# Expert-gate broadcast moved from PE selection matmuls to a DRAM round trip, with the layer-2 schedule and the last accumulations rearranged

A Trainium2 kernel in raw Bass, reviewed for correctness before it was run.

## The reference

~~~python
import numpy as np
import jax
import jax.numpy as jnp
def _softmax(x, axis=-1):
    return jax.nn.softmax(x, axis=axis)
def _gelu(x):
    return jax.nn.gelu(x, approximate=True)
def _silu(x):
    return jax.nn.silu(x)
def _sigmoid(x):
    return jax.nn.sigmoid(x)
def _layernorm(x, axis=-1, eps=1e-05):
    m = jnp.mean(x, axis=axis, keepdims=True)
    v = jnp.var(x, axis=axis, keepdims=True)
    return (x - m) / jnp.sqrt(v + eps)
def _scatter_add(tgt, idx, src, axis=0):
    return tgt.at[idx].add(src)
def _segment_sum(src, seg, n):
    return jax.ops.segment_sum(src, seg, n)
kernel_name = 'mk_metaformer_d1_conv_nchw256_r4_3e5cf8'
def setup_inputs(seed: int=0):
    np.random.seed(seed)
    _w = jnp.asarray
    def _rec_inputs():
        import jax
        import jax.numpy as jnp
        _gk = jax.random.key(seed)
        x = -0.0002928 + 1 * jax.random.normal(jax.random.fold_in(_gk, 1), (4, 64, 16, 16), jnp.float32)
        return x
    x = _rec_inputs()
    def _L0_conv_setup():
        import jax, jax.numpy as jnp
        import numpy as np
        B, C, H, W = (4, 64, 16, 16)
        D = 16
        key = jax.random.key(seed)
        ks = jax.random.split(key, 7)
        s_in = 1.0 / np.sqrt(C)
        return {'x': jax.random.normal(ks[0], (B, C, H, W), dtype=jnp.float32), 'wq': jax.random.uniform(ks[1], (D, C), jnp.float32, -s_in, s_in), 'bq': jax.random.uniform(ks[2], (D,), jnp.float32, -s_in, s_in), 'wk': jax.random.uniform(ks[3], (D, C), jnp.float32, -s_in, s_in), 'bk': jax.random.uniform(ks[4], (D,), jnp.float32, -s_in, s_in), 'wv': jax.random.uniform(ks[5], (C, C), jnp.float32, -s_in, s_in), 'bv': jax.random.uniform(ks[6], (C,), jnp.float32, -s_in, s_in)}
    _L0_conv_all = _L0_conv_setup()
    _L0_conv_in = {k: v for k, v in _L0_conv_all.items() if k in ('wq', 'bq', 'wk', 'bk', 'wv', 'bv')}
    del _L0_conv_all
    def _L0_ffn_setup():
        import jax, jax.numpy as jnp
        import numpy as np
        TOP_K = 2
        LN_EPS = 1e-05
        key = jax.random.key(seed)
        ks = jax.random.split(key, 8)
        B, S, D, E, H = (16, 256, 64, 8, 256)
        x = jax.random.normal(ks[0], (B, S, D), dtype=jnp.float32)
        Wr = jax.random.normal(ks[1], (D, E), dtype=jnp.float32) * 0.1
        br = jnp.zeros((E,), dtype=jnp.float32)
        ln_g = jnp.ones((E, D), dtype=jnp.float32)
        ln_b = jnp.zeros((E, D), dtype=jnp.float32)
        W1 = jax.random.normal(ks[2], (E, D, H), dtype=jnp.float32) * (1.0 / np.sqrt(D))
        b1 = jnp.zeros((E, H), dtype=jnp.float32)
        W2 = jax.random.normal(ks[3], (E, H, D), dtype=jnp.float32) * (1.0 / np.sqrt(H))
        b2 = jnp.zeros((E, D), dtype=jnp.float32)
        return {'x': x, 'Wr': Wr, 'br': br, 'ln_g': ln_g, 'ln_b': ln_b, 'W1': W1, 'b1': b1, 'W2': W2, 'b2': b2}
    _L0_ffn_all = _L0_ffn_setup()
    _L0_ffn_in = {k: v for k, v in _L0_ffn_all.items() if k in ('Wr', 'br', 'ln_g', 'ln_b', 'W1', 'b1', 'W2', 'b2')}
    del _L0_ffn_all
    return {'x': x, 'L0_conv_wq': _L0_conv_in['wq'], 'L0_conv_bq': _L0_conv_in['bq'], 'L0_conv_wk': _L0_conv_in['wk'], 'L0_conv_bk': _L0_conv_in['bk'], 'L0_conv_wv': _L0_conv_in['wv'], 'L0_conv_bv': _L0_conv_in['bv'], 'L0_ffn_Wr': _L0_ffn_in['Wr'], 'L0_ffn_br': _L0_ffn_in['br'], 'L0_ffn_ln_g': _L0_ffn_in['ln_g'], 'L0_ffn_ln_b': _L0_ffn_in['ln_b'], 'L0_ffn_W1': _L0_ffn_in['W1'], 'L0_ffn_b1': _L0_ffn_in['b1'], 'L0_ffn_W2': _L0_ffn_in['W2'], 'L0_ffn_b2': _L0_ffn_in['b2']}
def reference(x, L0_conv_wq, L0_conv_bq, L0_conv_wk, L0_conv_bk, L0_conv_wv, L0_conv_bv, L0_ffn_Wr, L0_ffn_br, L0_ffn_ln_g, L0_ffn_ln_b, L0_ffn_W1, L0_ffn_b1, L0_ffn_W2, L0_ffn_b2):
    import jax
    import jax.numpy as jnp
    def _L0_conv_ref(x, wq, bq, wk, bk, wv, bv):
        import jax, jax.numpy as jnp
        import numpy as np
        B, C, H, W = (4, 64, 16, 16)
        D = 16
        b, c, h, w = x.shape
        xf = x.reshape(b, c, h * w)
        q = jnp.einsum('dc,bcn->bnd', wq, xf) + bq
        k = jnp.einsum('dc,bcn->bdn', wk, xf) + bk[:, None]
        v = jnp.einsum('oc,bcn->bon', wv, xf) + bv[:, None]
        attn = jax.nn.softmax(jnp.einsum('bnd,bdm->bnm', q, k), axis=-1)
        out = jnp.einsum('bcm,bnm->bcn', v, attn)
        return out.reshape(b, c, h, w)
    def _L0_ffn_ref(x, Wr, br, ln_g, ln_b, W1, b1, W2, b2):
        import jax, jax.numpy as jnp
        import numpy as np
        TOP_K = 2
        LN_EPS = 1e-05
        B, S, D = x.shape
        N = B * S
        xt = x.reshape(N, D)
        logits = xt @ Wr + br
        probs = jax.nn.softmax(logits, axis=-1)
        top_p, top_idx = jax.lax.top_k(probs, TOP_K)
        weights = top_p / top_p.sum(axis=-1, keepdims=True)
        mu = xt.mean(axis=-1, keepdims=True)
        var = ((xt - mu) ** 2).mean(axis=-1, keepdims=True)
        xn = (xt - mu) * jax.lax.rsqrt(var + LN_EPS)
        xe = xn[None, :, :] * ln_g[:, None, :] + ln_b[:, None, :]
        h = jax.nn.gelu(jnp.einsum('end,edh->enh', xe, W1) + b1[:, None, :], approximate=False)
        y = jnp.einsum('enh,ehd->end', h, W2) + b2[:, None, :]
        y_tok = jnp.transpose(y, (1, 0, 2))
        sel = jnp.take_along_axis(y_tok, top_idx[:, :, None], axis=1)
        out = (weights[:, :, None] * sel).sum(axis=1)
        return out.reshape(B, S, D)
    def _gn(v, G=32, eps=1e-05):
        B_, C_, H_, W_ = v.shape
        g = v.reshape(B_, G, C_ // G, H_, W_)
        m = jnp.mean(g, axis=(2, 3, 4), keepdims=True)
        s = jnp.var(g, axis=(2, 3, 4), keepdims=True)
        return ((g - m) / jnp.sqrt(s + eps)).reshape(v.shape)
    def _ln_c(v, eps=1e-06):
        m = jnp.mean(v, axis=1, keepdims=True)
        s = jnp.var(v, axis=1, keepdims=True)
        return (v - m) / jnp.sqrt(s + eps)
    def _ln_t(v, eps=1e-05):
        m = jnp.mean(v, axis=-1, keepdims=True)
        s = jnp.var(v, axis=-1, keepdims=True)
        return (v - m) / jnp.sqrt(s + eps)
    def _to_tokens(v):
        B_, C_, H_, W_ = v.shape
        return v.reshape(B_, C_, H_ * W_).transpose(0, 2, 1)
    def _from_tokens(t, like):
        B_, C_, H_, W_ = like.shape
        return t.transpose(0, 2, 1).reshape(B_, C_, H_, W_)
    x = x + _L0_conv_ref(_ln_c(x), L0_conv_wq, L0_conv_bq, L0_conv_wk, L0_conv_bk, L0_conv_wv, L0_conv_bv)
    t = _to_tokens(x)
    t = t + _L0_ffn_ref(_ln_t(t), L0_ffn_Wr, L0_ffn_br, L0_ffn_ln_g, L0_ffn_ln_b, L0_ffn_W1, L0_ffn_b1, L0_ffn_W2, L0_ffn_b2)
    x = _from_tokens(t, x)
    return x
_drawn_inputs = setup_inputs
def setup_inputs(seed=0):
    import zlib
    import numpy as np
    out = dict(_drawn_inputs(seed))
    spreads = {'L0_ffn_br': (0.0, 0.1),
     'L0_ffn_ln_g': (1.0, 0.2),
     'L0_ffn_ln_b': (0.0, 0.1),
     'L0_ffn_b1': (0.0, 0.1),
     'L0_ffn_b2': (0.0, 0.1)}
    factors = {}
    for name, (base, spread) in spreads.items():
        noise = np.random.default_rng([zlib.crc32(name.encode()), seed]).standard_normal(out[name].shape)
        drawn = base * np.exp(spread * noise) if base else spread * noise
        out[name] = jnp.asarray(drawn.astype(out[name].dtype))
    for name, factor in factors.items():
        out[name] = (out[name] * factor).astype(out[name].dtype)
    return out
~~~

## The kernel before

This version passed the check below.

Parts that the change does not touch are left out, as marked.

~~~python
from contextlib import ExitStack
import concourse.bass as bass
from concourse import mybir
F32 = mybir.dt.float32
F16 = mybir.dt.float16
U32 = mybir.dt.uint32
ALU = mybir.AluOpType
ACT = mybir.ActivationFunctionType
AX_X = mybir.AxisListType.X
P = 128
IMAGES, C, PIX = 4, 64, 256
D = 16
E, HID = 8, 256
HALVES = 2
IMG = IMAGES // HALVES
TOK = IMG * PIX
TILES = TOK // P
PT = PIX // P
J = HID // P
UNITS = E * J
PAIRS = E // 2
STEPS = HALVES * PAIRS
DB = 32
QK = 3 * DB
EPS_C, EPS_T = 1e-6, 1e-5
SG = 2.0 ** 10
SB = 2.0 ** 8
KG = 2 * E
WARM = 8
RING = 16
A_WQ, A_WK, A_WV, A_WR, A_BV, A_BQ, A_BK, A_END = 0, QK, 2 * QK, 2 * QK + C, 2 * QK + C + E, \
    2 * QK + 2 * C + E, 2 * QK + 2 * C + E + 1, 2 * QK + 2 * C + E + 2
F_G, F_B, F_B1, F_BR, F_END = 0, E, 2 * E, 2 * E + UNITS, 3 * E + UNITS
def slot(t):
    return IMG * (t % PT) + t // PT
def build_block(nc, x, attn_w, ffn_w, w1, w2, b2, out):
    with ExitStack() as ctx:
        def sb(name, shape, dt=F32):
            return ctx.enter_context(nc.sbuf_tensor(name, shape, dt))
        def sem(name):
            return ctx.enter_context(nc.semaphore(name))
        banks = ctx.enter_context(nc.psum_tensor("banks", [P, 8, 512], F32))
        ps_x1 = banks[:, 0, 0:P]
        ps_q = [banks[0:C, 1 + k, 0:P] for k in range(2)]
        ps_k = [banks[C:P, 1 + k, 0:PIX] for k in range(2)]
        ps_qk = [banks[:, 1 + k, 0:PIX] for k in range(2)]
        ps_V = [banks[:, 1 + k, 0:P] for k in range(2)]
        ps_S = [banks[:, 4 + PT * k:4 + PT * k + PT, 0:PIX] for k in range(2)]
        ps_PT = [banks[:, 4 + PT * k:4 + PT * k + PT, 0:PIX] for k in range(2)]
        ps_O = banks[:, 3, 0:P].rearrange("p (t c) -> p t c", t=PT)
        ps_x2 = banks[:, 0, 0:P]
        ps_L = [banks[:, 3 * h, 0:TILES * E] for h in range(HALVES)]
        ps_gates = [banks[:, 5 - 2 * h, :] for h in range(HALVES)]
        ps_z = [banks[:, k:k + PT, :] for k in (1, 6)]
        ps_y = [banks[:, 4, :], banks[:, 0, :]]
        ps_G = banks[:, 5, :]
        ps_b2 = banks[:, 3, 0:PAIRS]
        ps_out = banks[:, 3, 0:TILES * C].rearrange("p (t c) -> p t c", t=TILES)
        ps_end = [banks[:, k, 0:IMG * C].rearrange("p (t c) -> p t c", t=IMG) for k in (3, 1)]
        X = sb("X", [P, IMAGES * PT, C])
        WQK = sb("WQK", [P, PT, P])
        WV = sb("WV", [P, PT, C])
        WR = sb("WR", [P, PT, E])
        BV = sb("BV", [P, C])
        BQK = sb("BQK", [P, 2])
        PF = sb("PF", [P, F_END])
        LB = sb("LB", [P, E])
        B2F = sb("B2F", [PAIRS, 2 * C])
        B2T = sb("B2T", [P, PAIRS])
        W1F = sb("W1F", [P, E, J, P])
        W2F = sb("W2F", [P, UNITS, C])
        ident = sb("ident", [P, P])
        identh = sb("identh", [P, P], F16)
        fold = sb("fold", [P, C])
        sel = sb("sel", [P, E, C], F16)
        zeros = sb("zeros", [P, TOK], F16)
        iota = sb("iota", [P, E])
        half = sb("half", [P, 2, PT])
        warm = sb("warm", [1, 1])
        def both(name, shape, dt=F32):
            return [sb(f"{name}{h}", shape, dt) for h in range(HALVES)]
        st = both("st", [P, TILES, 6])
        mv = both("mv", [P, TILES, 2])
# ... lines 84 to 87 left out
        QS = both("QS", [C, IMG, P])
        KS = both("KS", [C, TILES, P])
        XV = both("XV", [P, TILES, C])
        V = both("V", [P, TILES, C])
# ... lines 92 to 94 left out
        PR = both("PR", [P, TILES, PIX])
        PTS = both("PTS", [P, IMG, PT, PIX])
        T = both("T", [P, TILES, C])
# ... lines 98 to 102 left out
        XF = both("XF", [P, IMG, P])
        XE = both("XE", [P, E, PIX])
        inv2 = both("inv2", [P, TILES])
        ratio = both("ratio", [P, TILES])
        LS = both("LS", [P, TILES, E])
        LG = both("LG", [P, TILES, E])
# ... lines 109 to 111 left out
        gap = both("gap", [P, TILES])
        th = both("th", [P, TILES])
        wab = both("wab", [P, 2, TILES])
        hot = both("hot", [P, 2, TILES, E])
        part = both("part", [P, 2, TILES, E])
        gate = both("gate", [P, TILES, E])
        gcut = both("gcut", [P, TILES, P], F16)
        gateT = both("gateT", [P, TOK], F16)
        H = sb("H", [P, RING, TOK])
        GS = both("GS", [P, TOK])
        gated = both("gated", [P, TOK])
        acc = both("acc", [P, TOK])
        last_sum = sb("last_sum", [P, PIX])
        res = both("res", [P, TILES, C])
        x_in = [sem(f"x_in{k}") for k in range(3)]
        w_clear = sem("w_clear")
# ... lines 128 to 136 left out
        w2_in = sem("w2_in")
        out_done = sem("out_done")
        zeros_ready = sem("zeros_ready")
        half_ready = sem("half_ready")
        ident_clear = sem("ident_clear")
        ident_ready = sem("ident_ready")
        identh_ready = sem("identh_ready")
        fold_ready = sem("fold_ready")
        sel_step = sem("sel_step")
        sel_ready = sem("sel_ready")
        iota_ready = sem("iota_ready")
        gcut_clear = sem("gcut_clear")
        b2_ps = sem("b2_ps")
        b2_ready = sem("b2_ready")
        st_ready = sem("st_ready")
        mv_ready = sem("mv_ready")
        var1_ready = sem("var1_ready")
        rs1_ready = sem("rs1_ready")
# ... lines 155 to 183 left out
        ratio_ready = sem("ratio_ready")
        scaled_ready = sem("scaled_ready")
        logits_ready = sem("logits_ready")
        top_ready = sem("top_ready")
        gap_ready = sem("gap_ready")
        topi_ready = sem("topi_ready")
        topf_ready = sem("topf_ready")
        hot_ready = sem("hot_ready")
        th_ready = sem("th_ready")
        wab_ready = sem("wab_ready")
        part_ready = sem("part_ready")
        gate_ready = sem("gate_ready")
        gcut_hi = sem("gcut_hi")
        gcut_ready = sem("gcut_ready")
        gates_ps = sem("gates_ps")
        gateT_ready = sem("gateT_ready")
        z_ready = sem("z_ready")
        h_ready = sem("h_ready")
        G_ps = sem("G_ps")
        gs_ready = sem("gs_ready")
        y_ps = sem("y_ps")
        gated_ready = sem("gated_ready")
        acc_ready = sem("acc_ready")
        last_ready = sem("last_ready")
        out_ps = sem("out_ps")
        res_ready = sem("res_ready")
        block = ctx.enter_context(nc.Block())
        @block.sync
        def _(sp):
            sp.dma_start(X[:, 0:PT, :], x[:, 0:PT, :]).then_inc(x_in[0], 16)
            sp.dma_start(X[:, PT:TILES, :], x[:, PT:TILES, :]).then_inc(x_in[1], 16)
            sp.wait_ge(w_clear, 1)
            for k in range(PT):
                rows = slice(C * k, C * k + C)
                sp.dma_start(WQK[rows, 0, DB * k:DB * k + DB], attn_w[rows, A_WQ:A_WQ + DB]).then_inc(wqk_in, 16)
            sp.dma_start(X[:, TILES:2 * TILES, :], x[:, TILES:2 * TILES, :]).then_inc(x_in[2], 16)
            for k in range(PT):
                rows = slice(C * k, C * k + C)
                sp.dma_start(WV[rows, k, :], attn_w[rows, A_WV:A_WV + C]).then_inc(wv_in, 16)
            sp.dma_start(BV[:, :], attn_w[:, A_BV:A_BV + C]).then_inc(bv_in, 16)
            sp.dma_start(W1F[:, 0:2, :, :], w1[:, 0:2, :, :]).then_inc(w1_in[0], 16)
            sp.dma_start(PF[:, :], ffn_w).then_inc(ffn_in, 16)
            for k in range(2):
                sp.dma_start(LB[C * k:C * k + C, :], ffn_w[0:C, F_B:F_B + E]).then_inc(lb_in, 16)
            sp.dma_start(W1F[:, 2:E, :, :], w1[:, 2:E, :, :]).then_inc(w1_in[1], 16)
            for k in range(PT):
                rows = slice(C * k, C * k + C)
                sp.dma_start(WR[rows, k, :], attn_w[rows, A_WR:A_WR + E]).then_inc(wr_in, 16)
            sp.dma_start(W2F[:, :, :], w2).then_inc(w2_in, 16)
            sp.dma_start(B2F[:, :], b2[0, :, :].rearrange("(p k) c -> p (k c)", k=2)).then_inc(b2_in, 16)
            for n in range(0, TILES, PT):
                sp.wait_ge(res_ready, n // PT + 1)
                sp.dma_start(out[:, n:n + PT, :], res[0][:, n:n + PT, :]).then_inc(out_done, 16)
            for k in range(PT):
                sp.wait_ge(res_ready, IMG + k + 1)
                sp.dma_start(out[:, TILES + k:2 * TILES:PT, :], res[1][:, k:TILES:PT, :]).then_inc(out_done, 16)
            sp.wait_ge(out_done, 16 * 2 * HALVES)
        @block.gpsimd
        def _(pool):
            def first_pow(i):
                h, im = i // IMG, slice(PT * (i % IMG), PT * (i % IMG) + PT)
                pool.wait_ge(half_ready, 1)
                pool.wait_ge(var1_ready, i + 1)
                nc.gpsimd.tensor_tensor(rs1[h][:, im], base1[h][:, im], half[:, 0, :], ALU.pow)\
                    .then_inc(rs1_ready, 1)
            def second_pow(i):
                h, im = i // IMG, slice(PT * (i % IMG), PT * (i % IMG) + PT)
                pool.wait_ge(var2_ready, i + 1)
                nc.gpsimd.tensor_tensor(rs2[h][:, :, im], base2[h][:, :, im], half[:, :, :], ALU.pow)\
                    .then_inc(rs2_ready, 1)
            def add_bias(h):
                pool.wait_ge(x_in[1 if h == 0 else 2], 16)
                if h == 0:
                    pool.wait_ge(x_in[0], 16)
                pool.wait_ge(bv_in, 16)
                nc.gpsimd.tensor_tensor(XV[h][:, :, :], X[:, TILES * h:TILES * h + TILES, :],
                                        BV[:, :].unsqueeze(1).broadcast_to([P, TILES, C]),
                                        ALU.add).then_inc(xv_ready, 1)
            def stretch(h, e):
                pool.wait_ge(ffn_in, 16)
                pool.wait_ge(lb_in, 32)
                pool.wait_ge(XF_ready, IMG * (h + 1))
                nc.gpsimd.tensor_scalar(XE[h][:, e, :], XF[h][:, :, :].rearrange("p i n -> p (i n)"),
                                        PF[:, F_G + e:F_G + e + 1], LB[:, e:e + 1],
                                        ALU.mult, ALU.add).then_inc(xe_ready, 1)
            def select_rows():
                nc.gpsimd.memset(sel[:, :, :], 0.0).then_inc(sel_step, 1)
                for k in range(2):
                    pool.wait_ge(sel_step, k + 1)
                    last = nc.gpsimd.affine_select(out=sel[:, :, :], in_=sel[:, :, :], compare_op=ALU.not_equal,
                                                   fill=1.0 / SG, base=-E * k, pattern=[[-1, E], [0, C]],
                                                   channel_multiplier=1)
                    last.then_inc(sel_step if k == 0 else sel_ready, 1)
            def add_up(s):
                h, p = s // PAIRS, s % PAIRS
                pool.wait_ge(gated_ready, s + 1)
                if p > 1:
                    pool.wait_ge(acc_ready, (PAIRS - 1) * h + p - 1)
                nc.gpsimd.tensor_tensor(acc[h][:, :], acc[h][:, :], gated[s % 2][:, :], ALU.add)\
                    .then_inc(acc_ready, 1)
            nc.gpsimd.memset(zeros[:, :], 0.0).then_inc(zeros_ready, 1)
            nc.gpsimd.memset(half[:, :, :], -0.5).then_inc(half_ready, 1)
            nc.gpsimd.memset(ident[:, :], 0.0).then_inc(ident_clear, 1)
            pool.wait_ge(ident_clear, 1)
            nc.gpsimd.affine_select(out=ident[:, :], in_=ident[:, :], compare_op=ALU.not_equal, fill=1.0,
                                    base=0, pattern=[[-1, P]], channel_multiplier=1).then_inc(ident_ready, 1)
            for h in range(HALVES):
                nc.gpsimd.memset(gcut[h][:, :, :], 0.0).then_inc(gcut_clear, 1)
            first_pow(0)
            first_pow(1)
            pool.wait_ge(ident_ready, 1)
            nc.gpsimd.tensor_copy(identh[:, :], ident[:, :]).then_inc(identh_ready, 1)
            nc.gpsimd.tensor_tensor(fold[:, :], ident[:, 0:C], ident[:, C:P], ALU.add).then_inc(fold_ready, 1)
            for e in range(E):
                last = nc.gpsimd.memset(iota[:, e:e + 1], float(e))
            last.then_inc(iota_ready, 1)
            add_bias(0)
            first_pow(2)
            first_pow(3)
            add_bias(1)
            second_pow(0)
            second_pow(1)
            select_rows()
            for e in range(1, 8):
                stretch(0, e)
            second_pow(2)
            second_pow(3)
            for e in range(0, 8):
                stretch(1, e)
# ... lines 313 to 318 left out
        def _(act):
            def turn_x1(i):
                act.wait_ge(x1_ps, i + 1)
                nc.scalar.copy(X1T[i // IMG][:, i % IMG, :], ps_x1).then_inc(X1T_ready, 1)
            def queries(i):
                act.wait_ge(bqk_in, 32)
# ... lines 325 to 327 left out
            def values(i):
                n = PT * (i % IMG)
                act.wait_ge(V_ps, i + 1)
                nc.scalar.copy(V[i // IMG][:, n:n + PT, :], ps_V[i % 2].rearrange("p (t c) -> p t c", t=PT))\
                    .then_inc(V_ready, 1)
            def exps(i):
# ... lines 334 to 340 left out
            def probs(i):
                act.wait_ge(PT_ps, i + 1)
                nc.scalar.copy(PTS[i // IMG][:, i % IMG, 0, :], ps_PT[i % 2][:, 0, :]).then_inc(PT_even, 1)
            def stretch_first(i):
                act.wait_ge(ffn_in, 16)
# ... lines 346 to 349 left out
            def turn_x2(i):
                act.wait_ge(x2_ps, i + 1)
                nc.scalar.copy(XF[i // IMG][:, i % IMG, :], ps_x2).then_inc(XF_ready, 1)
            def gelu_table():
                act.wait_ge(half_ready, 1)
                nc.scalar.activation(warm[:, :], half[0:1, 0, 0:1], ACT.Gelu)
            def tanh(h):
                act.wait_ge(gap_ready, h + 1)
                nc.scalar.activation(th[h][:, :], gap[h][:, :], ACT.Tanh, scale=0.5).then_inc(th_ready, 1)
            def turn_gates(h):
                act.wait_ge(gates_ps, h + 1)
                nc.scalar.copy(gateT[h][:, :], ps_gates[h]).then_inc(gateT_ready, 1)
            def gelu(g):
                u, r, j = g % UNITS, g % RING, g % J
                act.wait_ge(z_ready, PT * J * (g // J + 1))
                if g >= RING:
                    act.wait_ge(y_ps, 2 * ((g - RING) // (2 * J) + 1))
                nc.scalar.activation(H[:, r, :].rearrange("p (t n) -> p t n", t=PT),
                                     ps_z[g // J % 2][:, :, PIX * j:PIX * j + PIX], ACT.Gelu,
                                     bias=PF[:, F_B1 + u:F_B1 + u + 1]).then_inc(h_ready, 1)
            nc.scalar.activation(warm[:, :], nc.const_aps.tensor(0.0, [1, 1], F32), ACT.Exp)
            act.wait_ge(w_clear, 1)
            for k in range(PT):
                rows = slice(C * k, C * k + C)
                act.dma_start(WQK[rows, k, C:P], attn_w[rows, A_WK:A_WK + C]).then_inc(wqk_in, 16)
            for k in range(PT):
# ... lines 376 to 420 left out
        def _(dve):
# ... lines 422 to 445 left out
            def keys(i):
# ... lines 447 to 449 left out
                nc.vector.tensor_scalar(KS[i // IMG][:, n:n + PT, :].rearrange("p t n -> p (t n)"), ps_k[i % 2],
                                        BQK[C:P, 1:2], None, ALU.add).then_inc(k_ready, 1)
            def peaks(i):
                im = slice(PT * (i % IMG), PT * (i % IMG) + PT)
# ... lines 454 to 499 left out
            def route(h, stage):
# ... lines 501 to 507 left out
                elif stage == 2:
                    dve.wait_ge(L_ps, h + 1)
                    dve.wait_ge(ratio_ready, h + 1)
                    nc.vector.tensor_tensor(LS[h][:, :, :], ps_L[h].rearrange("p (t e) -> p t e", t=TILES),
                                            ratio[h][:, :].unsqueeze(2).broadcast_to([P, TILES, E]), ALU.mult)\
                        .then_inc(scaled_ready, 1)
                elif stage == 3:
                    dve.wait_ge(scaled_ready, h + 1)
                    nc.vector.tensor_tensor(LG[h][:, :, :], LS[h][:, :, :],
                                            PF[:, F_BR:F_BR + E].unsqueeze(1).broadcast_to([P, TILES, E]),
                                            ALU.add).then_inc(logits_ready, 1)
                elif stage == 4:
                    dve.wait_ge(logits_ready, h + 1)
                    for t in range(TILES):
                        last = nc.vector.max(top[h][:, t, :], LG[h][:, t, :])
                    last.then_inc(top_ready, 1)
                elif stage == 5:
                    dve.wait_ge(top_ready, h + 1)
                    nc.vector.tensor_tensor(gap[h][:, :], top[h][:, :, 0], top[h][:, :, 1], ALU.subtract)\
                        .then_inc(gap_ready, 1)
                    for t in range(TILES):
                        last = nc.vector.max_index(topi[h][:, t, :], top[h][:, t, :], LG[h][:, t, :])
                    last.then_inc(topi_ready, 1)
                elif stage == 6:
                    dve.wait_ge(topi_ready, h + 1)
                    nc.vector.tensor_copy(topf[h][:, :, :], topi[h][:, :, 0:2]).then_inc(topf_ready, 1)
                elif stage == 7:
                    dve.wait_ge(iota_ready, 1)
                    dve.wait_ge(topf_ready, h + 1)
# ... lines 537 to 539 left out
                                                       topf[h][:, :, k:k + 1].broadcast_to([P, TILES, E]),
                                                       ALU.is_equal)
                    last.then_inc(hot_ready, 1)
                elif stage == 8:
                    dve.wait_ge(th_ready, h + 1)
                    for k in range(2):
                        last = nc.vector.tensor_scalar(wab[h][:, k, :], th[h][:, :], (0.5 - k) * SG, 0.5 * SG,
                                                       ALU.mult, ALU.add)
                    last.then_inc(wab_ready, 1)
                elif stage == 9:
                    dve.wait_ge(wab_ready, h + 1)
                    dve.wait_ge(hot_ready, h + 1)
                    for k in range(2):
                        last = nc.vector.tensor_tensor(part[h][:, k, :, :], hot[h][:, k, :, :],
                                                       wab[h][:, k, :].unsqueeze(2).broadcast_to([P, TILES, E]),
                                                       ALU.mult)
                    last.then_inc(part_ready, 1)
                elif stage == 10:
                    dve.wait_ge(part_ready, h + 1)
                    nc.vector.tensor_tensor(gate[h][:, :, :], part[h][:, 0, :, :], part[h][:, 1, :, :],
                                            ALU.add).then_inc(gate_ready, 1)
                elif stage == 11:
                    dve.wait_ge(gate_ready, h + 1)
                    dve.wait_ge(gcut_clear, h + 1)
                    nc.vector.tensor_copy(gcut[h][:, :, 0:E], gate[h][:, :, :]).then_inc(gcut_hi, 1)
                elif stage == 12:
                    dve.wait_ge(gcut_hi, h + 1)
                    nc.vector.tensor_tensor(gcut[h][:, :, E:KG], gate[h][:, :, :], gcut[h][:, :, 0:E],
                                            ALU.subtract).then_inc(gcut_ready, 1)
            def keep_gates(s):
                dve.wait_ge(G_ps, 2 * (s + 1))
                if s > 1:
                    dve.wait_ge(gated_ready, s - 1)
                nc.vector.tensor_copy(GS[s % 2][:, :], ps_G).then_inc(gs_ready, 1)
            def weigh(s):
                h, p = s // PAIRS, s % PAIRS
                dve.wait_ge(y_ps, 2 * (s + 1))
                dve.wait_ge(gs_ready, s + 1)
                if s == 0:
                    dve.wait_ge(b2_ready, 1)
                if p > 0 and s > 2:
                    dve.wait_ge(acc_ready, (PAIRS - 1) * ((s - 2) // PAIRS) + max((s - 2) % PAIRS, 0))
                dst = acc[h] if p == 0 else gated[s % 2]
                cuts = 2 if s == STEPS - 1 else 1
                for k in range(cuts):
                    cols = slice(TOK // cuts * k, TOK // cuts * (k + 1))
                    nc.vector.scalar_tensor_tensor(out=dst[:, cols], in0=ps_y[s % 2][:, cols], scalar=B2T[:, p:p + 1],
                                                   in1=GS[s % 2][:, cols], op0=ALU.add, op1=ALU.mult)\
                        .then_inc(gated_ready, 1)
            def add_last():
                dve.wait_ge(gated_ready, STEPS + 1)
                dve.wait_ge(acc_ready, 2 * PAIRS - 3)
                nc.vector.tensor_tensor(last_sum[:, :], gated[1][:, PIX:TOK], acc[1][:, PIX:TOK], ALU.add)\
                    .then_inc(last_ready, 1)
            def turn_b2():
                dve.wait_ge(b2_ps, 1)
                nc.vector.tensor_copy(B2T[:, :], ps_b2).then_inc(b2_ready, 1)
            def finish(h):
                if h == 0:
                    dve.wait_ge(out_ps, 1)
                    for n in range(0, TILES, PT):
                        nc.vector.tensor_tensor(res[0][:, n:n + PT, :], ps_out[:, n:n + PT, :],
                                                T[0][:, n:n + PT, :], ALU.add).then_inc(res_ready, 1)
                else:
                    for k in range(PT):
                        dve.wait_ge(out_ps, 2 + k)
                        nc.vector.tensor_tensor(res[1][:, k:TILES:PT, :], ps_end[k], T[1][:, k:TILES:PT, :], ALU.add)\
                            .then_inc(res_ready, 1)
            nc.vector.memset(WQK[:, :, :], 0.0)
# ... lines 609 to 647 left out
            second_norm(1)
            route(0, 0)
            peaks(3)
            route(0, 1)
            invert_sums(2)
            probs(2)
            for stage in range(2, 6):
                route(0, stage)
            probs(3)
            route(0, 6)
            invert_sums(3)
            route(0, 7)
            route(0, 8)
            sum_tokens(2)
            route(0, 9)
            second_stats(2)
            route(0, 10)
            second_moments(2)
            route(0, 11)
            second_variance(2)
            route(0, 12)
            sum_tokens(3)
            second_stats(3)
            second_moments(3)
            second_norm(2)
            second_variance(3)
            route(1, 0)
            second_norm(3)
            for stage in range(1, 7):
                route(1, stage)
            route(1, 8)
            route(1, 7)
            for stage in range(9, 13):
                route(1, stage)
            keep_gates(0)
            weigh(0)
            keep_gates(1)
            weigh(1)
            keep_gates(2)
            weigh(2)
            keep_gates(3)
            weigh(3)
            keep_gates(4)
            weigh(4)
            keep_gates(5)
            weigh(5)
            keep_gates(6)
            weigh(6)
            keep_gates(7)
            finish(0)
            weigh(7)
            add_last()
            finish(1)
        @block.tensor
        def _(pe):
            def keep_warm(bank, n):
                for _ in range(n):
                    nc.tensor.matmul(banks[:, bank, :], zeros[:, 0:P], zeros[:, :], start=True, stop=True)
            def turn_x1(i):
                n = PT * (i % IMG)
                pe.wait_ge(x1_ready, i + 1)
                if i > 0:
                    pe.wait_ge(X1T_ready, i)
                nc.tensor.transpose(ps_x1, X1[i // IMG][:, n:n + PT, :].rearrange("p t c -> p (t c)"),
                                    ident[:, :]).then_inc(x1_ps, 1)
            def queries_keys(i):
                pe.wait_ge(wqk_in, 64)
# ... lines 715 to 717 left out
                for t in range(PT):
                    last = nc.tensor.matmul(ps_qk[i % 2][:, P * t:P * t + P], WQK[:, t, :],
                                            X1T[i // IMG][:, i % IMG, :], start=True, stop=True)
                last.then_inc(qk_ps, 1)
            def values(i):
                pe.wait_ge(wv_in, 32)
                pe.wait_ge(q_ready, i + 1)
                pe.wait_ge(k_ready, i + 1)
                nc.tensor.matmul(ps_V[i % 2], X1T[i // IMG][:, i % IMG, :], WV[:, :, :].rearrange("p t c -> p (t c)"),
                                 start=True, stop=True).then_inc(V_ps, 1)
            def scores(i):
                n = PT * (i % IMG)
# ... lines 730 to 734 left out
                for t in range(PT):
                    rows = slice(DB * t, DB * t + DB)
                    nc.tensor.matmul(ps_S[i % 2][:, t, :], QS[i // IMG][rows, i % IMG, :],
                                     KS[i // IMG][rows, n:n + PT, :].rearrange("p t n -> p (t n)"),
                                     start=True, stop=True).then_inc(S_ps, 1)
            def turn_probs(i):
                pe.wait_ge(prob_ready, i + 1)
# ... lines 742 to 760 left out
            def turn_x2(i):
                n = PT * (i % IMG)
                pe.wait_ge(x2_ready, i + 1)
                if i == 0:
                    pe.wait_ge(X1T_ready, IMAGES)
                else:
                    pe.wait_ge(XF_ready, i)
                if i == IMG:
                    pe.wait_ge(scaled_ready, 1)
                nc.tensor.transpose(ps_x2, X2[i // IMG][:, n:n + PT, :].rearrange("p t c -> p (t c)"),
                                    ident[:, :]).then_inc(x2_ps, 1)
            def logits(h):
                pe.wait_ge(wr_in, 32)
# ... lines 774 to 776 left out
                for i in range(IMG):
                    last = nc.tensor.matmul(ps_L[h][:, PT * E * i:PT * E * i + PT * E], XF[h][:, i, :],
                                            WR[:, :, :].rearrange("p t e -> p (t e)"), start=True, stop=True)
                last.then_inc(L_ps, 1)
            def layer1(q):
                h, e = q // E, q % E
                pe.wait_ge(w1_in[0 if e < 2 else 1], 16)
                if q == 0:
                    pe.wait_ge(xe_first, IMG)
                else:
                    pe.wait_ge(xe_ready, q)
                if q == 0:
                    pe.wait_ge(V_ready, IMAGES)
                elif q == 1:
                    pe.wait_ge(PT_even, IMAGES)
                    pe.wait_ge(PT_odd, IMAGES)
                if q > 1:
                    pe.wait_ge(h_ready, J * (q - 1))
                for j in range(J):
                    for k in range(PT):
                        rows = slice(C * k, C * k + C)
                        nc.tensor.matmul(ps_z[q % 2][:, k, PIX * j:PIX * j + PIX], W1F[rows, e, j, :],
                                         XE[h][rows, e, :], start=True, stop=True).then_inc(z_ready, 1)
            def turn_gates(h):
                pe.wait_ge(identh_ready, 1)
                pe.wait_ge(gcut_ready, h + 1)
                if h == 0:
                    pe.wait_ge(PT_odd, IMG + 1)
                for t in range(TILES):
                    last = nc.tensor.matmul(ps_gates[h][:, P * slot(t):P * slot(t) + P], gcut[h][:, t, :],
                                            identh[:, :], start=True, stop=True)
                last.then_inc(gates_ps, 1)
            def spread(s):
                h, p = s // PAIRS, s % PAIRS
                pe.wait_ge(sel_ready, 1)
                pe.wait_ge(gateT_ready, h + 1)
                if s > 0:
                    pe.wait_ge(gs_ready, s)
                for k in range(2):
                    nc.tensor.matmul(ps_G[C * k:C * k + C, :], sel[:, 2 * p + k, :], gateT[h][:, :],
                                     start=True, stop=True).then_inc(G_ps, 1)
            def layer2(s):
                p = s % PAIRS
                pe.wait_ge(w2_in, 16)
                if s == 0:
                    pe.wait_ge(PT_even, IMG + 1)
                elif s == 1:
                    pe.wait_ge(XF_ready, IMAGES)
                else:
                    pe.wait_ge(gated_ready, s - 1)
                pe.wait_ge(h_ready, 2 * J * (s + 1))
                for j in range(J):
                    for k in range(2):
                        u = J * (2 * p + k) + j
                        mm = nc.tensor.matmul(ps_y[s % 2][C * k:C * k + C, :], W2F[:, u, :],
                                              H[:, (2 * J * s + J * k + j) % RING, :],
                                              start=(j == 0), stop=(j == J - 1))
                        if j == J - 1:
                            mm.then_inc(y_ps, 1)
            def turn_b2():
                pe.wait_ge(b2_in, 16)
                pe.wait_ge(t_ready, IMG)
                nc.tensor.transpose(ps_b2, B2F[:, :], ident[0:PAIRS, 0:PAIRS]).then_inc(b2_ps, 1)
            def fold_sum():
                pe.wait_ge(fold_ready, 1)
                pe.wait_ge(acc_ready, PAIRS - 1)
                pe.wait_ge(gateT_ready, HALVES)
                for t in range(TILES):
                    last = nc.tensor.matmul(ps_out[:, t, :], acc[0][:, P * slot(t):P * slot(t) + P], fold[:, :],
                                            start=True, stop=True)
                last.then_inc(out_ps, 1)
            def fold_even():
                pe.wait_ge(acc_ready, 2 * PAIRS - 3)
                pe.wait_ge(res_ready, IMG)
                for k in range(IMG):
                    nc.tensor.matmul(ps_end[0][:, k, :], acc[1][:, P * k:P * k + P], fold[:, :],
                                     start=(k == 0), stop=False, skip_group_check=True)
                pe.wait_ge(gated_ready, STEPS)
                for k in range(IMG):
                    last = nc.tensor.matmul(ps_end[0][:, k, :], gated[1][:, P * k:P * k + P], fold[:, :],
                                            start=False, stop=True, skip_group_check=True)
                last.then_inc(out_ps, 1)
            def fold_odd():
                pe.wait_ge(last_ready, 1)
                pe.wait_ge(h_ready, HALVES * UNITS)
                for k in range(IMG):
                    last = nc.tensor.matmul(ps_end[1][:, k, :], last_sum[:, P * k:P * k + P], fold[:, :],
                                            start=True, stop=True)
                last.then_inc(out_ps, 1)
            pe.wait_ge(zeros_ready, 1)
# ... lines 867 to 909 left out
            turn_x2(2)
            layer2(0)
            turn_x2(3)
            layer1(4)
            logits(1)
            layer1(5)
            spread(0)
            layer1(6)
            layer1(7)
            turn_gates(1)
            layer1(8)
            layer2(1)
            spread(1)
            layer1(9)
            spread(2)
            layer1(10)
            layer2(2)
            spread(3)
            layer1(11)
            layer2(3)
            layer1(12)
            layer2(4)
            spread(4)
            layer1(13)
            spread(5)
            layer1(14)
            layer2(5)
            layer1(15)
            layer2(6)
            spread(6)
            fold_sum()
            spread(7)
            layer2(7)
            fold_even()
            fold_odd()
_OUTS = [((P, IMAGES * PT, C), 'float32')]
def laid_out(x, L0_conv_wq, L0_conv_bq, L0_conv_wk, L0_conv_bk, L0_conv_wv, L0_conv_bv, L0_ffn_Wr,
             L0_ffn_br, L0_ffn_ln_g, L0_ffn_ln_b, L0_ffn_W1, L0_ffn_b1, L0_ffn_W2, L0_ffn_b2):
# ... lines 948 to 951 left out
    for top in (0, C):
        rows = slice(top, top + C)
        for b in range(3):
            a[rows, A_WQ + DB * b:A_WQ + DB * b + D] = L0_conv_wq.T
# ... lines 956 to 972 left out
def kernel(**inputs):
# ... lines 974 to 979 left out
    for name, a in laid_out(**{k: _np.asarray(v) for k, v in inputs.items()}).items():
        a = _np.ascontiguousarray(a)
        arrays[f"in_{name}_dram"] = a
        args.append(nc.dram_tensor(f"in_{name}_dram", a.shape, _mybir.dt.from_np(a.dtype), kind="ExternalInput").ap())
    for i, (shape, dtype) in enumerate(_OUTS):
        dt = _mybir.dt.from_np(_np.dtype(dtype))
        args.append(nc.dram_tensor(f"out_{i}_dram", shape, dt, kind="ExternalOutput").ap())
# ... lines 987 to 991 left out
~~~

## The change

The per-token expert gates used to be split into two fp16 parts, transposed, and spread over 64 partitions by selection matmuls and DVE copies. This version transposes the fp32 gates once per half on the PE and stores the eight rows in an internal DRAM tensor. The SP queue then loads each row back as a 64-partition broadcast into one half of its step's own `GS[s]` buffer. That takes `spread` off the PE and `keep_gates` off the DVE, so `layer2` can run earlier, and the last Pool addition is cut in two so the final folds can start sooner.

~~~diff
--- before.py
+++ after.py
@@ -22,11 +22,8 @@
 STEPS = HALVES * PAIRS
 DB = 32
 QK = 3 * DB
 EPS_C, EPS_T = 1e-6, 1e-5
-SG = 2.0 ** 10
-SB = 2.0 ** 8
-KG = 2 * E
 WARM = 8
 RING = 16
 A_WQ, A_WK, A_WV, A_WR, A_BV, A_BQ, A_BK, A_END = 0, QK, 2 * QK, 2 * QK + C, 2 * QK + C + E, \
     2 * QK + 2 * C + E, 2 * QK + 2 * C + E + 1, 2 * QK + 2 * C + E + 2
@@ -38,8 +35,9 @@
         def sb(name, shape, dt=F32):
             return ctx.enter_context(nc.sbuf_tensor(name, shape, dt))
         def sem(name):
             return ctx.enter_context(nc.semaphore(name))
+        gates_kept = nc.dram_tensor("gates_kept", [HALVES, E, TOK], F32, kind="Internal").ap()
         banks = ctx.enter_context(nc.psum_tensor("banks", [P, 8, 512], F32))
         ps_x1 = banks[:, 0, 0:P]
         ps_q = [banks[0:C, 1 + k, 0:P] for k in range(2)]
         ps_k = [banks[C:P, 1 + k, 0:PIX] for k in range(2)]
@@ -49,12 +47,11 @@
         ps_PT = [banks[:, 4 + PT * k:4 + PT * k + PT, 0:PIX] for k in range(2)]
         ps_O = banks[:, 3, 0:P].rearrange("p (t c) -> p t c", t=PT)
         ps_x2 = banks[:, 0, 0:P]
         ps_L = [banks[:, 3 * h, 0:TILES * E] for h in range(HALVES)]
-        ps_gates = [banks[:, 5 - 2 * h, :] for h in range(HALVES)]
+        ps_gates = banks[0:E, 5, :]
         ps_z = [banks[:, k:k + PT, :] for k in (1, 6)]
         ps_y = [banks[:, 4, :], banks[:, 0, :]]
-        ps_G = banks[:, 5, :]
         ps_b2 = banks[:, 3, 0:PAIRS]
         ps_out = banks[:, 3, 0:TILES * C].rearrange("p (t c) -> p t c", t=TILES)
         ps_end = [banks[:, k, 0:IMG * C].rearrange("p (t c) -> p t c", t=IMG) for k in (3, 1)]
         X = sb("X", [P, IMAGES * PT, C])
@@ -69,11 +66,9 @@
         B2T = sb("B2T", [P, PAIRS])
         W1F = sb("W1F", [P, E, J, P])
         W2F = sb("W2F", [P, UNITS, C])
         ident = sb("ident", [P, P])
-        identh = sb("identh", [P, P], F16)
         fold = sb("fold", [P, C])
-        sel = sb("sel", [P, E, C], F16)
         zeros = sb("zeros", [P, TOK], F16)
         iota = sb("iota", [P, E])
         half = sb("half", [P, 2, PT])
         warm = sb("warm", [1, 1])
@@ -114,12 +109,11 @@
         wab = both("wab", [P, 2, TILES])
         hot = both("hot", [P, 2, TILES, E])
         part = both("part", [P, 2, TILES, E])
         gate = both("gate", [P, TILES, E])
-        gcut = both("gcut", [P, TILES, P], F16)
-        gateT = both("gateT", [P, TOK], F16)
+        gateT = both("gateT", [E, TOK])
         H = sb("H", [P, RING, TOK])
-        GS = both("GS", [P, TOK])
+        GS = [sb(f"GS{s}", [P, TOK]) for s in range(STEPS)]
         gated = both("gated", [P, TOK])
         acc = both("acc", [P, TOK])
         last_sum = sb("last_sum", [P, PIX])
         res = both("res", [P, TILES, C])
@@ -139,14 +133,10 @@
         zeros_ready = sem("zeros_ready")
         half_ready = sem("half_ready")
         ident_clear = sem("ident_clear")
         ident_ready = sem("ident_ready")
-        identh_ready = sem("identh_ready")
         fold_ready = sem("fold_ready")
-        sel_step = sem("sel_step")
-        sel_ready = sem("sel_ready")
         iota_ready = sem("iota_ready")
-        gcut_clear = sem("gcut_clear")
         b2_ps = sem("b2_ps")
         b2_ready = sem("b2_ready")
         st_ready = sem("st_ready")
         mv_ready = sem("mv_ready")
@@ -192,17 +182,15 @@
         th_ready = sem("th_ready")
         wab_ready = sem("wab_ready")
         part_ready = sem("part_ready")
         gate_ready = sem("gate_ready")
-        gcut_hi = sem("gcut_hi")
-        gcut_ready = sem("gcut_ready")
         gates_ps = sem("gates_ps")
         gateT_ready = sem("gateT_ready")
         z_ready = sem("z_ready")
         h_ready = sem("h_ready")
-        G_ps = sem("G_ps")
-        gs_ready = sem("gs_ready")
         y_ps = sem("y_ps")
+        gates_in = [sem(f"gates_in{s}") for s in range(STEPS)]
+        gates_out = [sem(f"gates_out{h}") for h in range(HALVES)]
         gated_ready = sem("gated_ready")
         acc_ready = sem("acc_ready")
         last_ready = sem("last_ready")
         out_ps = sem("out_ps")
@@ -230,8 +218,17 @@
                 rows = slice(C * k, C * k + C)
                 sp.dma_start(WR[rows, k, :], attn_w[rows, A_WR:A_WR + E]).then_inc(wr_in, 16)
             sp.dma_start(W2F[:, :, :], w2).then_inc(w2_in, 16)
             sp.dma_start(B2F[:, :], b2[0, :, :].rearrange("(p k) c -> p (k c)", k=2)).then_inc(b2_in, 16)
+            for s in range(STEPS):
+                h, p = s // PAIRS, s % PAIRS
+                if p == 0:
+                    sp.wait_ge(gateT_ready, h + 1)
+                    sp.dma_start(gates_kept[h, :, :], gateT[h][:, :]).then_inc(gates_out[h], 16)
+                    sp.wait_ge(gates_out[h], 16)
+                for k in range(2):
+                    sp.dma_start(GS[s][C * k:C * k + C, :], gates_kept[h, 2 * p + k, :].partition_broadcast(C))\
+                        .then_inc(gates_in[s], 16)
             for n in range(0, TILES, PT):
                 sp.wait_ge(res_ready, n // PT + 1)
                 sp.dma_start(out[:, n:n + PT, :], res[0][:, n:n + PT, :]).then_inc(out_done, 16)
             for k in range(PT):
@@ -265,35 +262,27 @@
                 pool.wait_ge(XF_ready, IMG * (h + 1))
                 nc.gpsimd.tensor_scalar(XE[h][:, e, :], XF[h][:, :, :].rearrange("p i n -> p (i n)"),
                                         PF[:, F_G + e:F_G + e + 1], LB[:, e:e + 1],
                                         ALU.mult, ALU.add).then_inc(xe_ready, 1)
-            def select_rows():
-                nc.gpsimd.memset(sel[:, :, :], 0.0).then_inc(sel_step, 1)
-                for k in range(2):
-                    pool.wait_ge(sel_step, k + 1)
-                    last = nc.gpsimd.affine_select(out=sel[:, :, :], in_=sel[:, :, :], compare_op=ALU.not_equal,
-                                                   fill=1.0 / SG, base=-E * k, pattern=[[-1, E], [0, C]],
-                                                   channel_multiplier=1)
-                    last.then_inc(sel_step if k == 0 else sel_ready, 1)
             def add_up(s):
                 h, p = s // PAIRS, s % PAIRS
                 pool.wait_ge(gated_ready, s + 1)
                 if p > 1:
                     pool.wait_ge(acc_ready, (PAIRS - 1) * h + p - 1)
-                nc.gpsimd.tensor_tensor(acc[h][:, :], acc[h][:, :], gated[s % 2][:, :], ALU.add)\
-                    .then_inc(acc_ready, 1)
+                cuts = 2 if s == STEPS - 2 else 1
+                for k in range(cuts):
+                    cols = slice(TOK // cuts * k, TOK // cuts * (k + 1))
+                    nc.gpsimd.tensor_tensor(acc[h][:, cols], acc[h][:, cols], gated[s % 2][:, cols], ALU.add)\
+                        .then_inc(acc_ready, 1)
             nc.gpsimd.memset(zeros[:, :], 0.0).then_inc(zeros_ready, 1)
             nc.gpsimd.memset(half[:, :, :], -0.5).then_inc(half_ready, 1)
             nc.gpsimd.memset(ident[:, :], 0.0).then_inc(ident_clear, 1)
             pool.wait_ge(ident_clear, 1)
             nc.gpsimd.affine_select(out=ident[:, :], in_=ident[:, :], compare_op=ALU.not_equal, fill=1.0,
                                     base=0, pattern=[[-1, P]], channel_multiplier=1).then_inc(ident_ready, 1)
-            for h in range(HALVES):
-                nc.gpsimd.memset(gcut[h][:, :, :], 0.0).then_inc(gcut_clear, 1)
             first_pow(0)
             first_pow(1)
             pool.wait_ge(ident_ready, 1)
-            nc.gpsimd.tensor_copy(identh[:, :], ident[:, :]).then_inc(identh_ready, 1)
             nc.gpsimd.tensor_tensor(fold[:, :], ident[:, 0:C], ident[:, C:P], ALU.add).then_inc(fold_ready, 1)
             for e in range(E):
                 last = nc.gpsimd.memset(iota[:, e:e + 1], float(e))
             last.then_inc(iota_ready, 1)
@@ -302,9 +291,8 @@
             first_pow(3)
             add_bias(1)
             second_pow(0)
             second_pow(1)
-            select_rows()
             for e in range(1, 8):
                 stretch(0, e)
             second_pow(2)
             second_pow(3)
@@ -357,9 +345,9 @@
                 act.wait_ge(gap_ready, h + 1)
                 nc.scalar.activation(th[h][:, :], gap[h][:, :], ACT.Tanh, scale=0.5).then_inc(th_ready, 1)
             def turn_gates(h):
                 act.wait_ge(gates_ps, h + 1)
-                nc.scalar.copy(gateT[h][:, :], ps_gates[h]).then_inc(gateT_ready, 1)
+                nc.scalar.copy(gateT[h][:, :], ps_gates).then_inc(gateT_ready, 1)
             def gelu(g):
                 u, r, j = g % UNITS, g % RING, g % J
                 act.wait_ge(z_ready, PT * J * (g // J + 1))
                 if g >= RING:
@@ -542,9 +530,9 @@
                     last.then_inc(hot_ready, 1)
                 elif stage == 8:
                     dve.wait_ge(th_ready, h + 1)
                     for k in range(2):
-                        last = nc.vector.tensor_scalar(wab[h][:, k, :], th[h][:, :], (0.5 - k) * SG, 0.5 * SG,
+                        last = nc.vector.tensor_scalar(wab[h][:, k, :], th[h][:, :], 0.5 - k, 0.5,
                                                        ALU.mult, ALU.add)
                     last.then_inc(wab_ready, 1)
                 elif stage == 9:
                     dve.wait_ge(wab_ready, h + 1)
@@ -557,25 +545,12 @@
                 elif stage == 10:
                     dve.wait_ge(part_ready, h + 1)
                     nc.vector.tensor_tensor(gate[h][:, :, :], part[h][:, 0, :, :], part[h][:, 1, :, :],
                                             ALU.add).then_inc(gate_ready, 1)
-                elif stage == 11:
-                    dve.wait_ge(gate_ready, h + 1)
-                    dve.wait_ge(gcut_clear, h + 1)
-                    nc.vector.tensor_copy(gcut[h][:, :, 0:E], gate[h][:, :, :]).then_inc(gcut_hi, 1)
-                elif stage == 12:
-                    dve.wait_ge(gcut_hi, h + 1)
-                    nc.vector.tensor_tensor(gcut[h][:, :, E:KG], gate[h][:, :, :], gcut[h][:, :, 0:E],
-                                            ALU.subtract).then_inc(gcut_ready, 1)
-            def keep_gates(s):
-                dve.wait_ge(G_ps, 2 * (s + 1))
-                if s > 1:
-                    dve.wait_ge(gated_ready, s - 1)
-                nc.vector.tensor_copy(GS[s % 2][:, :], ps_G).then_inc(gs_ready, 1)
             def weigh(s):
                 h, p = s // PAIRS, s % PAIRS
                 dve.wait_ge(y_ps, 2 * (s + 1))
-                dve.wait_ge(gs_ready, s + 1)
+                dve.wait_ge(gates_in[s], 32)
                 if s == 0:
                     dve.wait_ge(b2_ready, 1)
                 if p > 0 and s > 2:
                     dve.wait_ge(acc_ready, (PAIRS - 1) * ((s - 2) // PAIRS) + max((s - 2) % PAIRS, 0))
@@ -583,13 +558,13 @@
                 cuts = 2 if s == STEPS - 1 else 1
                 for k in range(cuts):
                     cols = slice(TOK // cuts * k, TOK // cuts * (k + 1))
                     nc.vector.scalar_tensor_tensor(out=dst[:, cols], in0=ps_y[s % 2][:, cols], scalar=B2T[:, p:p + 1],
-                                                   in1=GS[s % 2][:, cols], op0=ALU.add, op1=ALU.mult)\
+                                                   in1=GS[s][:, cols], op0=ALU.add, op1=ALU.mult)\
                         .then_inc(gated_ready, 1)
             def add_last():
                 dve.wait_ge(gated_ready, STEPS + 1)
-                dve.wait_ge(acc_ready, 2 * PAIRS - 3)
+                dve.wait_ge(acc_ready, 2 * PAIRS - 2)
                 nc.vector.tensor_tensor(last_sum[:, :], gated[1][:, PIX:TOK], acc[1][:, PIX:TOK], ALU.add)\
                     .then_inc(last_ready, 1)
             def turn_b2():
                 dve.wait_ge(b2_ps, 1)
@@ -662,11 +637,9 @@
             route(0, 9)
             second_stats(2)
             route(0, 10)
             second_moments(2)
-            route(0, 11)
             second_variance(2)
-            route(0, 12)
             sum_tokens(3)
             second_stats(3)
             second_moments(3)
             second_norm(2)
@@ -676,26 +649,18 @@
             for stage in range(1, 7):
                 route(1, stage)
             route(1, 8)
             route(1, 7)
-            for stage in range(9, 13):
-                route(1, stage)
-            keep_gates(0)
+            route(1, 9)
+            route(1, 10)
             weigh(0)
-            keep_gates(1)
             weigh(1)
-            keep_gates(2)
             weigh(2)
-            keep_gates(3)
             weigh(3)
-            keep_gates(4)
             weigh(4)
-            keep_gates(5)
             weigh(5)
-            keep_gates(6)
+            finish(0)
             weigh(6)
-            keep_gates(7)
-            finish(0)
             weigh(7)
             add_last()
             finish(1)
         @block.tensor
@@ -797,25 +762,17 @@
                         rows = slice(C * k, C * k + C)
                         nc.tensor.matmul(ps_z[q % 2][:, k, PIX * j:PIX * j + PIX], W1F[rows, e, j, :],
                                          XE[h][rows, e, :], start=True, stop=True).then_inc(z_ready, 1)
             def turn_gates(h):
-                pe.wait_ge(identh_ready, 1)
-                pe.wait_ge(gcut_ready, h + 1)
+                pe.wait_ge(gate_ready, h + 1)
                 if h == 0:
                     pe.wait_ge(PT_odd, IMG + 1)
+                else:
+                    pe.wait_ge(gateT_ready, h)
                 for t in range(TILES):
-                    last = nc.tensor.matmul(ps_gates[h][:, P * slot(t):P * slot(t) + P], gcut[h][:, t, :],
-                                            identh[:, :], start=True, stop=True)
+                    last = nc.tensor.matmul(ps_gates[:, P * slot(t):P * slot(t) + P], gate[h][:, t, :], ident[:, :],
+                                            start=True, stop=True)
                 last.then_inc(gates_ps, 1)
-            def spread(s):
-                h, p = s // PAIRS, s % PAIRS
-                pe.wait_ge(sel_ready, 1)
-                pe.wait_ge(gateT_ready, h + 1)
-                if s > 0:
-                    pe.wait_ge(gs_ready, s)
-                for k in range(2):
-                    nc.tensor.matmul(ps_G[C * k:C * k + C, :], sel[:, 2 * p + k, :], gateT[h][:, :],
-                                     start=True, stop=True).then_inc(G_ps, 1)
             def layer2(s):
                 p = s % PAIRS
                 pe.wait_ge(w2_in, 16)
                 if s == 0:
@@ -839,9 +796,9 @@
                 nc.tensor.transpose(ps_b2, B2F[:, :], ident[0:PAIRS, 0:PAIRS]).then_inc(b2_ps, 1)
             def fold_sum():
                 pe.wait_ge(fold_ready, 1)
                 pe.wait_ge(acc_ready, PAIRS - 1)
-                pe.wait_ge(gateT_ready, HALVES)
+                pe.wait_ge(scaled_ready, HALVES)
                 for t in range(TILES):
                     last = nc.tensor.matmul(ps_out[:, t, :], acc[0][:, P * slot(t):P * slot(t) + P], fold[:, :],
                                             start=True, stop=True)
                 last.then_inc(out_ps, 1)
@@ -912,34 +869,26 @@
             turn_x2(3)
             layer1(4)
             logits(1)
             layer1(5)
-            spread(0)
+            layer2(1)
             layer1(6)
             layer1(7)
             turn_gates(1)
+            layer2(2)
             layer1(8)
-            layer2(1)
-            spread(1)
             layer1(9)
-            spread(2)
+            layer2(3)
             layer1(10)
-            layer2(2)
-            spread(3)
             layer1(11)
-            layer2(3)
+            layer2(4)
             layer1(12)
-            layer2(4)
-            spread(4)
             layer1(13)
-            spread(5)
+            layer2(5)
             layer1(14)
-            layer2(5)
             layer1(15)
+            fold_sum()
             layer2(6)
-            spread(6)
-            fold_sum()
-            spread(7)
             layer2(7)
             fold_even()
             fold_odd()
 _OUTS = [((P, IMAGES * PT, C), 'float32')]
~~~

## The check

The check is the build for the chip, then a run in the instruction-level simulator with its race detector on. The run must end, and the outputs must be finite and agree with the reference within bounds. The ways it can end:

A. it passes
B. a data race: two accesses to the same memory (SBUF, PSUM or DRAM) that nothing orders, a PSUM bank conflict among them
C. a semaphore race: a wait that different increments can meet, or an increment or clear that is not ordered with a wait and can change what the wait sees
D. deadlock or hang: instructions wait on each other for ever, whether the build finds the cycle, the simulator stops, or the run times out
E. NaN or inf turns up in an output or on the way
F. wrong values: finite, but they differ from the reference by more than the check allows
G. a read of memory that was never written or still holds another tile's data, or an access out of bounds
H. the build refuses the kernel: no space, an operand or instruction that the hardware rules do not allow, or a check of the builder such as low-precision accumulation
I. the chip stops the program with an error

## The review, before the run

**DRAM round trip.** ACT writes `gateT[h]` and raises `gateT_ready`. SP waits `gateT_ready, h + 1`, stores `gates_kept[h]`, and waits `gates_out[h], 16` before any read. The DMA page of the Trainium skill says queue order alone does not order such a pair; the full-count wait does. The halves use disjoint DRAM slices and separate semaphores.

**`GS[s]`.** There are eight buffers, each written once by two DMAs (partitions 0–63 and 64–127) and read once by `weigh(s)`. The wait `gates_in[s], 32` is the full sum of both DMAs, so no partial count can satisfy it. Row `2 * p + k` lands on rows `C*k..C*k+C`, matching the halves of `ps_y`. A repeated DRAM source is legal, and both sides are [64, 512].

**PSUM bank 5.** It now holds `ps_gates` for both halves.
- `turn_gates(0)` waits `PT_odd, IMG + 1`, as before, so image 2's odd block has been read.
- `turn_gates(1)` waits `gateT_ready, h`, which is 1, so ACT has read half 0.
- `ps_G` is gone and has no remaining user.
- Each transpose matmul uses `start=True` on its own columns. That clears bits, not data (PSUM page of the Trainium skill), and nothing accumulates there.

**PSUM bank 3.** `ps_gates[1]` has left it. The last content before `fold_sum` is `ps_L[1]`, read by route stage 2, and `scaled_ready, HALVES` is reached exactly by that read. `fold_even` still waits `res_ready, IMG`, met by `finish(0)`.

**`acc_ready` counts.** Increments come from s=1, 2, 3, 5 (1 to 4), then s=6 in two cuts (5, 6).
- `add_up(6)` waits 3+2−1 = 4.
- `fold_even` waits 5 and reads `acc[1]` columns 0–255, the first cut.
- `add_last` waits 6 and reads columns 256–511, the second cut.
- The `weigh` waits come to 1, 3, 3, 4 for s=3, 5, 6, 7, so the extra increment shifts none of them.

**New PE order.**
- `layer2(1)` before `layer1(6)` needs `h_ready` 8 and `XF_ready` 4. `layer1(6)` already needs 10, and `logits(1)` reads all of half 1's `XF`.
- `layer2(2)` after `turn_gates(1)` needs `weigh(0)`. That needs `gate_ready` 2 (waited just before), `gates_in[0]` (from `gateT_ready` 1) and `layer2(0)`.
- `layer2(3)`, `layer2(4)` and `layer2(5)` need `weigh(1)`, `weigh(2)` and `weigh(3)`, whose `layer2` steps are already issued.
- `layer2(6)` needs `weigh(4)`, hence `gateT_ready` 2. The old `spread(4)` needed that before `layer1(13)`, so the unchanged ACT order supplies it in time.
- `fold_sum` needs `add_up(3)` only. `finish(0)` before `weigh(6)` needs `fold_sum`, which precedes `layer2(6)` on the PE.
- The `H` ring: `gelu(24)` and `gelu(28)` need `y_ps` 6 and 8, from `layer2(2)` and `layer2(3)`, both now earlier.
- SP's new waits come after all its input loads, and outputs come after all gate loads, so no cycle forms.

**Layout and numerics.** `gate[h][:, t, :]` is [128, 8]; against the identity it gives [8, 128] at `slot(t)`, the old column order. Dropping `SG` in stage 8 matches removing `1.0 / SG` from `sel`. The weights become 0.5 ± 0.5·tanh(gap/2), the two-way softmax. The path is now fp32 throughout.

**Reads and space.** `gate` is fully written by stage 10. `ident` is used by earlier PE transposes that carry no wait of their own, so the PE must have waited for it already. `GS` grows by 12 KiB per partition; from the visible shapes the total is roughly 130 KiB, below the roughly 208 KiB usable in the Trainium skill's SBUF page. Semaphores grow by two net.

**Least trusted place.** The build side of the round trip: `kind="Internal"`, `partition_broadcast(C)`, and whether an unseen line still names a removed constant such as `SB`. All look regular. Next is the unseen ACT order, bounded by the old PE schedule as worked out above.

Chances: A 88%, B 3%, C 1%, D 3%, E 0.5%, F 1.5%, G 1%, H 2%, I 0%.

Forecast: A

## The result

The version passed the check. It also gave the right result on a Trainium2 chip.

## Why

The version passed, and the lines below show why the risky places hold. No run left any of them out, so every slip named here is not run.

**The DRAM round trip.** ACT fills `gateT[h]` and raises `gateT_ready`. SP waits for it, stores to `gates_kept[h]`, and then executes `sp.wait_ge(gates_out[h], 16)` before issuing the loads. Without that wait only the shared queue would stand between a write and a read of the same DRAM bytes, and the DMA page used in the review says a queue does not order them.

**The broadcast loads.** SP issues them with no wait on DVE. That is safe because `GS = [sb(f"GS{s}", [P, TOK]) for s in range(STEPS)]` gives each step its own buffer, so none is written twice. With the old two buffers, step 2's load could overwrite what `weigh(0)` was reading. Each step also has its own semaphore, and `dve.wait_ge(gates_in[s], 32)` asks for the sum of both its DMAs. A single counter over all steps could have let increments from later loads stand in for missing ones.

**Bank 5.** The two halves used to take banks 5 and 3; now both use `ps_gates = banks[0:E, 5, :]`. The new branch `pe.wait_ge(gateT_ready, h)` asks for 1 at h = 1, which is ACT's read of half 0. Without it, no visible line would keep the second set of matmuls off a bank ACT may still be reading.

**The split addition.** `add_up` now increments twice at s = 6. Steps 1, 2, 3 and 5 bring `acc_ready` to 4, and the two cuts bring it to 5 and 6.
- `fold_even` waits 5 and reads `acc[1]` columns 0–255, the first cut.
- `add_last` reads columns 256–511, the second cut, and its wait was raised to `2 * PAIRS - 2`, which is 6.
- Left at `2 * PAIRS - 3`, that wait would have passed while Pool could still be writing those columns.
- The waits in `weigh` come to 1, 3, 3 and 4, below the new increments, so their meaning is unchanged.

**The new PE order.** In code order `layer2(2)` now precedes `layer1(8)`, and it waits for `weigh(0)`. That step needs `gate_ready` 2 on DVE, which `turn_gates(1)` has already waited for, and the half-0 gate loads, which start at `gateT_ready` 1. Neither depends on `layer1(8)`. `layer2(5)` now precedes `layer1(14)` and waits for `weigh(3)`, which also needs `acc_ready` 1 from Pool. The visible Pool work, `stretch(1, e)`, waits on inputs, `lb_in` and `XF_ready`, not on late PE work, so no visible line closes a cycle there.

**Bank 3.** `ps_gates[1]` has left it, so `fold_sum` no longer has to wait for ACT's read there. `scaled_ready, HALVES` is DVE's read of `ps_L[1]`. It also follows from `acc_ready`, since `weigh(3)` comes after half 1's routing on DVE.

**Numerics.** `SG` left stage 8 together with the `1.0 / SG` in `sel`. Removing only one would have scaled every gate by 1024 or its inverse.

The evidence does not settle the left-out ACT order, the left-out list of `add_up` calls, where PE waits for `ident`, or whether the change is faster.

## On a chip

On the chip, descriptors on one queue of a DMA engine start in order, but an earlier write need not have landed when a later DMA reads the same bytes; here the code's full-count wait on `gates_out[h]` covers the store, the one on `gates_in[s]` covers the loads, and the chip run gave the right result. This rests on the DMA page and the code; how many chip runs were made is not shown.

## The review in hindsight

The forecast was right. The step that decided it was the count of `acc_ready` after the split: "Increments come from s=1, 2, 3, 5 (1 to 4), then s=6 in two cuts (5, 6)", matched against the column ranges that `fold_even` and `add_last` read. The bank 5 step, which tied `turn_gates(1)` to ACT's read of half 0, closed another new hazard.

One step was thinner than it looked. For `layer2(5)` the review stopped at "whose `layer2` steps are already issued". `weigh(3)` also waits for `acc_ready` 1, so Pool belongs in that chain. The visible `stretch` waits do not depend on the later PE work, but the `add_up` calls are left out, so the pass, not the visible code alone, closes the gap; the answer does not change.

## What to carry to other kernels

When one instruction that raises a counter is split in two, recompute every wait on that counter and match each value to the bytes its reader touches. When two buffers are merged into one PSUM bank, look for a new wait on the earlier reader. When data goes out to DRAM and back, look for a full-count wait between the store and the load, and a separate semaphore for each buffer being loaded, waited to the full sum of its loads.
